# A change to a kernel

A Trainium2 kernel in raw Bass. Each change is traced through the code before it is run; then its result is given, and at the end why.

## The inputs

From the reference program:

~~~python
kernel_name = 'mk_conv_preact_d2_conv_nchw1024_40ef30'
~~~

The reference program's inputs, by name, type and shape:

~~~text
x: float32 [16, 1024, 64, 64]
L0_conv_w_qkv: float32 [768, 1024]
L0_conv_temperature: float32 [8, 1, 1]
L0_conv_w_proj: float32 [1024, 256]
L0_conv_bn_gamma: float32 [1024]
L0_conv_bn_beta: float32 [1024]
L1_conv_w1: float32 [32, 32]
L1_conv_b1: float32 [32]
L1_conv_gn_gamma: float32 [32]
L1_conv_gn_beta: float32 [32]
L1_conv_w_dw: float32 [32, 1, 3, 3]
L1_conv_b_dw: float32 [32]
L1_conv_w_pw: float32 [32, 32]
L1_conv_b_pw: float32 [32]
L1_conv_w_fp: float32 [32, 32]
L1_conv_b_fp: float32 [32]
~~~

## The kernel

This version passes the check below. Parts that the changes do not touch are left out, as marked.

~~~python
import math
from contextlib import ExitStack
import numpy as np
import concourse.bass as bass
from concourse import mybir
F32 = mybir.dt.float32
BF16 = mybir.dt.bfloat16
ALU = mybir.AluOpType
ACT = mybir.ActivationFunctionType
AX = mybir.AxisListType
B, CH, H, W = 16, 1024, 64, 64
PIX = H * W
P = 128
TPB = CH // P
NT = B * TPB
GC = 32
NG = P // GC
HEADS, DPH = 8, 32
TD = HEADS * DPH
PH = PW = 16
LOW = PH * PW
# ... lines 22 to 28 stand in the diff
    ang = 2 * math.pi * np.outer(k, k) / 64
# ... lines 30 to 52 left out
    for dh in (-1, 0, 1):
        for dw in (-1, 0, 1):
            for d in (-1, 0, 1):
                m = np.zeros((2, 64, 2, 64))
                for ho in range(2):
                    hi = ho + dh - 2 * d
# ... lines 59 to 83 left out
TAP_FILLS = [(0, 11), (11, 11), (22, 10)]
# ... lines 85 to 88 left out
        self.sem, self.names, self.pos = sem, names, 0
    def done(self, name):
        assert self.names[self.pos] == name, (self.names[self.pos], name)
        self.pos = (self.pos + 1) % len(self.names)
        return self.sem
    def at(self, i, name):
        return i * len(self.names) + self.names.index(name) + 1
def begun(i):
    return not isinstance(i, int) or i >= 0
def build(nc, a, out):
    ctx = ExitStack()
    x_tiles = a["x"].rearrange("b (t p) h w -> (b t) p (h w)", p=P)
# ... lines 101 to 106 stand in the diff
        def sem(name):
            return ctx.enter_context(nc.semaphore(name))
        def steps(name, names):
            return Steps(sem(name), names)
        bank = [ctx.enter_context(nc.psum_tensor(f"bank{k}", [P, 512], F32)) for k in range(8)]
        ident = sb("ident", P)
        gones = sb("group_ones", P)
        gsel = sb("group_sel", NG)
# ... lines 115 to 125 left out
        wptbd = sb("wptbd", P)
        colw = sb("colw", 16)
        B1, GAMMA, BETA, BDW, BPW, BFP = range(6)
# ... lines 129 to 135 stand in the diff
        consts = [(ident, "c_ident"), (gones, "c_group_ones"), (gsel, "c_group_sel"), (csel, "c_chan_sel"), (gcols, "c_group_cols"),
# ... lines 137 to 140 left out
        at = [0]
        def carve(cols, dt=F32, parts=P):
            n = cols if dt == F32 else cols // 2
            v = arena[0:parts, at[0]:at[0] + n]
            at[0] += n
            assert at[0] <= ARENA, at[0]
            return v if dt == F32 else v.bitcast(BF16)
# ... lines 148 to 169 left out
        at[0] = mark
# ... lines 171 to 178 left out
        at[0] = 0
        X = [carve(PIX) for _ in range(2)]
        YS = [carve(17 * P, BF16, 96).rearrange("p (i c) -> p i c", i=17) for _ in range(2)]
        GT = carve(PIX)
# ... lines 183 to 185 left out
        SQ = [carve(512) for _ in range(2)]
        SIG = [carve(1024) for _ in range(4)]
        TR = carve(2048)
# ... lines 189 to 195 stand in the diff
        EDGE = carve(6)
        POWER = carve(1)
        SHW = [carve(P) for _ in range(2)]
        PAR = [carve(32) for _ in range(2)]
        SM = carve(64)
# ... lines 201 to 203 left out
        ALT = [carve(64) for _ in range(2)]
        ALTT = carve(P, F32, 64)
# ... lines 206 to 218 stand in the diff
        scalar_squares = steps("scalar_squares", ["sq"])
        tensor_imagestats = steps("tensor_imagestats", ["stats"])
        vector_imagestats = steps("vector_imagestats", ["mean", "msq", "var0", "var", "rstd", "r16", "shift"]
# ... lines 222 to 236 left out
        tensor_bn = steps("tensor_bn", ["z", "mean", "sq"])
        scalar_bn = steps("scalar_bn", ["std"])
        vector_low = steps("vector_low", ["ob"] + [f"{n}{k}" for k in range(2)
# ... lines 240 to 246 stand in the diff
                   + ["pairs", "rows", "alt", "total", "mean", "msq", "var", "shift", "std", "offset", "r64", "altn", "gx", "cat"])
# ... lines 248 to 251 left out
        turned = sem("gx_in_dram")
        g2l = sem("rows_layout_landed")
# ... lines 254 to 260 stand in the diff
        tensor_spectrum = steps("tensor_spectrum", ["nyqt"] + [f"h{k}" for k in range(8)] + ["nyq"]
                                + [f"w{k}" for k in range(8)] + ["chan"])
        scalar_spectrum = steps("scalar_spectrum", ["nyqt"] + [f"h{k}" for k in range(8)] + ["nyqsq"]
# ... lines 264 to 271 stand in the diff
        block = ctx.enter_context(nc.Block())
        N_CONST = len(consts) + 7 + 8
        @block.sync
        def _(sp):
# ... lines 276 to 310 left out
            with sp.Fori(0, B) as b:
                for k in range(2):
                    for s in range(3):
                        sp.wait_ge(vector_low.sem, vector_low.at(b, ("hi", "mid", "lo")[s] + str(k)))
                        dst = low3[bass.ds(b * TPB, TPB), s]
                        dst = dst.rearrange("t q c -> q t c")
                        src = part[k][s].rearrange("p (t c) -> p t c", t=TPB)
                        sp.dma_start(dst[16 + k * P:16 + (k + 1) * P], src).then_inc(lows[k], 16)
                        if k == 0:
                            sp.dma_start(dst[0:16], src[0:16]).then_inc(lows[k], 16)
                        else:
# ... lines 322 to 331 stand in the diff
                    for r in range(2):
# ... lines 333 to 372 stand in the diff
            period(1, 1)
            with sp.Fori(1, NT // 2 - 1) as pr:
                period(2 * pr, 0)
# ... lines 376 to 381 left out
        def _(pool):
# ... lines 383 to 407 left out
                pool.wait_ge(vector_gate.sem, vector_gate.at(i, "gvar"))
# ... lines 409 to 415 left out
        def _(act):
# ... lines 417 to 424 left out
                        act.wait_ge(tensor_imagestats.sem, tensor_imagestats.at(b - 1, "stats"))
# ... lines 426 to 457 left out
            act.wait_ge(vector_setup.sem, vector_setup.at(0, "half1"))
            def front(i, u):
                act.wait_ge(vector_front.sem, vector_front.at(i, "add7"))
                if begun(i - 1):
                    act.wait_ge(tensor_front.sem, tensor_front.at(i - 1, "stats"))
                    act.wait_ge(scalar_gate.sem, scalar_gate.at(i - 1, "sq"))
                act.activation(JUNK, X[u], ACT.Square, accum_out=PAR[u][:, 1:2]).then_inc(scalar_front.done("sq"), 1)
            def gate(i, u):
# ... lines 466 to 475 stand in the diff
                act.activation(SM[:, 12:13], SM[:, 9:10], ACT.Exp, bias=SM[:, 10:11]).then_inc(scalar_gate.done("expcol"), 1)
            def taps2(i):
                for k, (c0, n) in enumerate(TAP_FILLS):
                    act.wait_ge(tensor_taps.sem, tensor_taps.at(i, f"t{k}"))
                    if k == 0:
                        if begun(i - 1):
                            act.wait_ge(tensor_back.sem, tensor_back.at(i - 1, "wmap"))
# ... lines 483 to 488 stand in the diff
                    act.wait_ge(tensor_spectrum.sem, tensor_spectrum.at(i - 1, "nyq"))
                act.activation(ALTT, bank[6][0:64, 384:512], ACT.Copy).then_inc(scalar_spectrum.done("nyqt"), 1)
            def rows_done(i, k):
                act.wait_ge(tensor_spectrum.sem, tensor_spectrum.at(i, f"h{k}"))
                if k == 0 and begun(i - 1):
# ... lines 494 to 500 stand in the diff
                act.activation(SQN, bank[6][:, 384:448], ACT.Square).then_inc(scalar_spectrum.done("nyqsq"), 1)
                for k in range(8):
                    act.wait_ge(tensor_spectrum.sem, tensor_spectrum.at(i, f"w{k}"))
                    if k >= 2:
                        act.wait_ge(vector_spectrum.sem, vector_spectrum.at(i, f"w{k - 2}"))
# ... lines 506 to 512 stand in the diff
                        act.activation(MAG[:, 0:1024], MAG[:, 0:1024], ACT.Sqrt).then_inc(scalar_spectrum.done("root0"), 1)
                act.wait_ge(vector_spectrum.sem, vector_spectrum.at(i, "w7"))
                act.activation(MAG[:, 1024:2048], MAG[:, 1024:2048], ACT.Sqrt).then_inc(scalar_spectrum.done("root1"), 1)
            def nyquist_root(i):
                act.wait_ge(vector_spectrum.sem, vector_spectrum.at(i, "nyq"))
                if begun(i - 1):
# ... lines 519 to 525 stand in the diff
                        if begun(i - 1):
# ... lines 527 to 534 stand in the diff
                                   scale=0.5).then_inc(scalar_back.done(f"mean{q}"), 1)
            def period(i, u, new=True):
                nyquist_turned(i)
                for k in range(8):
# ... lines 539 to 553 stand in the diff
                period(2 * pr, 0)
                period(2 * pr + 1, 1)
            period(NT - 2, 0)
            period(NT - 1, 1, new=False)
        @block.vector
        def _(dve):
            dve.wait_ge(cst, 16 * N_CONST)
            dve.memset(taps[:, :], 0.0).then_inc(vector_taps_zero.done("zero"), 1)
# ... lines 562 to 569 stand in the diff
            dve.reciprocal(cw[:, 34:35], cw[:, 40:41]).then_inc(vector_setup.done("rsum"), 1)
            dve.wait_ge(vector_setup.sem, vector_setup.at(0, "rsum"))
            dve.tensor_tensor(cw[:, 35:36], cw[:, 41:42], cw[:, 34:35], op=ALU.mult).then_inc(vector_setup.done("s1"), 1)
# ... lines 573 to 575 left out
            dve.tensor_scalar(cw[:, 52:61], wdw[:, :], cw[:, 42:43], None, ALU.mult).then_inc(vector_setup.done("wp9"), 1)
            dve.wait_ge(vector_setup.sem, vector_setup.at(0, "wp9"))
            dve.wait_ge(vector_taps_zero.sem, vector_taps_zero.at(0, "zero"))
            dve.tensor_tensor(taps[:, 0:36].rearrange("p (t g) -> p t g", g=NG),
                              cw[:, 52:61].unsqueeze(2).to_broadcast([P, 9, NG]),
                              gsel[:, :].unsqueeze(1).to_broadcast([P, 9, NG]), op=ALU.mult).then_inc(vector_setup.done("taps"), 1)
            dve.tensor_tensor(cw[:, 36:37], cw[:, 35:36], colw[:, BPW:BPW + 1], op=ALU.mult).then_inc(vector_setup.done("c0"), 1)
            dve.wait_ge(vector_setup.sem, vector_setup.at(0, "c0"))
            dve.scalar_tensor_tensor(cw[:, 43:44], colw[:, BDW:BDW + 1], cw[:, 42:43], cw[:, 36:37],
# ... lines 585 to 591 stand in the diff
                dve.wait_ge(xl[s % XR], 16 * (2 * b + s // XR + 1))
                dve.tensor_reduce(pooled[0][:, s, :].rearrange("p (r c) -> p r c", r=PH),
                                  xr[s % XR].rearrange("p (r a c e) -> p r c a e", r=PH, a=4, c=PW),
# ... lines 595 to 598 left out
                        dve.wait_ge(tensor_imagestats.sem, tensor_imagestats.at(b - 1, "stats"))
                dve.tensor_reduce(st[:, s:s + 1], pooled[0][:, s, :], axis=AX.X, op=ALU.add).then_inc(vector_pool.done("sum"), 1)
            def image1(b):
                dve.wait_ge(tensor_imagestats.sem, tensor_imagestats.at(b, "stats"))
                n = 1.0 / (GC * PIX)
                dve.tensor_scalar(gn[:, 0:8], bank[0][:, 0:8], n, None, ALU.mult).then_inc(vector_imagestats.done("mean"), 1)
                dve.wait_ge(vector_imagestats.sem, vector_imagestats.at(b, "mean"))
# ... lines 606 to 644 left out
                dve.wait_ge(vector_head.sem, vector_head.at(n, "rsum"))
# ... lines 646 to 719 left out
            def low(b):
                if begun(b - 1):
                    dve.wait_ge(tensor_low.sem, tensor_low.at(b - 1, "y1"))
                src = oall[:, :, b, :] if isinstance(b, int) else oall[:, :, bass.ds(b, 1), :].squeeze(2)
# ... lines 724 to 753 left out
# ... lines 754 to 761 stand in the diff
            def sums(i, u):
                dve.wait_ge(vector_front.sem, vector_front.at(i, "add7"))
                dve.tensor_reduce(EO.rearrange("p (h e) -> p h e", e=2), X[u].rearrange("p (h w e) -> p h e w", h=64, e=2),
# ... lines 765 to 774 left out
            def variance(i, u):
                par = PAR[u]
                dve.wait_ge(tensor_front.sem, tensor_front.at(i, "stats"))
                n = 1.0 / (GC * PIX)
                dve.tensor_scalar(par[:, 2:3], bank[7][:, 0:1], n, None, ALU.mult).then_inc(vector_front.done("mean"), 1)
                dve.wait_ge(vector_front.sem, vector_front.at(i, "mean"))
                dve.tensor_scalar(par[:, 3:4], par[:, 2:3], par[:, 2:3], -EPS, ALU.mult, ALU.add).then_inc(vector_front.done("msq"), 1)
                dve.wait_ge(vector_front.sem, vector_front.at(i, "msq"))
                dve.scalar_tensor_tensor(par[:, 4:5], bank[7][:, 1:2], n, par[:, 3:4], op0=ALU.mult,
                                         op1=ALU.subtract).then_inc(vector_front.done("var"), 1)
            def normalise(i, u):
                par = PAR[u]
                dve.wait_ge(pool_front.sem, pool_front.at(i, "rstd"))
                dve.scalar_tensor_tensor(par[:, 7:8], par[:, 2:3], -1.0, par[:, 6:7], op0=ALU.mult,
                                         op1=ALU.mult).then_inc(vector_front.done("shift"), 1)
                dve.tensor_tensor(par[:, 5:6], par[:, 4:5], par[:, 6:7], op=ALU.mult).then_inc(vector_front.done("std"), 1)
                dve.wait_ge(vector_front.sem, vector_front.at(i, "std"))
# ... lines 792 to 802 stand in the diff
                dve.wait_ge(vector_front.sem, vector_front.at(i, "cat"))
# ... lines 804 to 821 left out
                dve.tensor_reduce(SM[:, 7:8], FR[:, 16:25], axis=AX.X, op=ALU.add).then_inc(vector_gate.done("dw"), 1)
# ... lines 823 to 845 stand in the diff
                dve.tensor_scalar(SM[:, 3:4], SM[:, 2:3], SM[:, 2:3], -EPS, ALU.mult, ALU.add).then_inc(vector_gate.done("gmsq"), 1)
                dve.wait_ge(tensor_gate.sem, tensor_gate.at(i, "lrow"))
                dve.tensor_reduce(SM[:, 10:11], bank[7][:, 320:352], axis=AX.X, op=ALU.max,
                                  negate=True).then_inc(vector_gate.done("max"), 1)
            def weights(i):
                dve.wait_ge(vector_gate.sem, vector_gate.at(i, "gmsq"))
# ... lines 852 to 856 left out
                dve.wait_ge(vector_gate.sem, vector_gate.at(i, "rsum"))
                dve.wait_ge(pool_gate.sem, pool_gate.at(i, "rstd"))
                dve.tensor_tensor(SM[:, 14:15], SM[:, 12:13], SM[:, 13:14], op=ALU.mult).then_inc(vector_gate.done("s2"), 1)
# ... lines 860 to 868 left out
            def constant(i):
                dve.wait_ge(tensor_gate.sem, tensor_gate.at(i, "const"))
                dve.tensor_tensor(SM[:, 19:20], bank[7][:, 66:67], wts0[:, :], op=ALU.add).then_inc(vector_gate.done("kcon"), 1)
            def nyquist(i):
                dve.wait_ge(scalar_spectrum.sem, scalar_spectrum.at(i, "nyqsq"))
                dve.tensor_tensor(SQN[:, 1:32], SQN[:, 1:32], SQN[:, 33:64], op=ALU.add).then_inc(vector_spectrum.done("nyq"), 1)
            def squares(i, k):
                sign, half_, octet = k // 4, (k // 2) % 2, k % 2
                dve.wait_ge(scalar_spectrum.sem, scalar_spectrum.at(i, f"w{k}"))
                if k:
                    dve.wait_ge(vector_spectrum.sem, vector_spectrum.at(i, f"w{k - 1}"))
                elif begun(i - 1):
                    dve.wait_ge(tensor_spectrum.sem, tensor_spectrum.at(i - 1, "chan"))
                c = sign * 1024 + octet * 512
                dve.tensor_tensor(MAG[64 * half_:64 * half_ + 64, c:c + 512], SQ[k % 2][0:64, :], SQ[k % 2][64:128, :],
                                  op=ALU.add).then_inc(vector_spectrum.done(f"w{k}"), 1)
            def frequency_map(i):
                dve.wait_ge(tensor_spectrum.sem, tensor_spectrum.at(i, "chan"))
                if begun(i - 1):
                    dve.wait_ge(tensor_back.sem, tensor_back.at(i - 1, "fmap"))
                fm = bank[6][0:64, 128:256].rearrange("p (s j k) -> p s j k", s=2, j=2)
                dst = FM.rearrange("p (j f) -> p j f", j=2)
# ... lines 891 to 943 stand in the diff
                period(2 * pr, 0, pr)
                period(2 * pr + 1, 1, pr + 1)
            period(NT - 2, 0, NT // 2 - 1)
            period(NT - 1, 1, 0, new=False)
        @block.tensor
        def _(pe):
            mm = pe.matmul
# ... lines 951 to 958 stand in the diff
            mm(bank[0][:, 1:2], gones[:, :], cw[:, 43:44], start=True, stop=True).then_inc(tensor_setup.done("const"), 1)
            pe.wait_ge(vector_setup.sem, vector_setup.at(0, "argw"))
# ... lines 961 to 965 left out
                mm(bank[0][:, 0:16], gones[:, :], st, start=True, stop=True).then_inc(tensor_imagestats.done("stats"), 1)
# ... lines 967 to 984 left out
            def head1(b, h):
                n = b * TPB + h
                lo, o = 32 * (h % 4), h // 4
# ... lines 988 to 1048 left out
            ins.then_inc(tensor_bn.done("mean"), 1)
# ... lines 1050 to 1079 left out
            def stats(i, u):
                pe.wait_ge(vector_front.sem, vector_front.at(i, "total"))
                pe.wait_ge(scalar_front.sem, scalar_front.at(i, "sq"))
                if begun(i - 1):
                    pe.wait_ge(vector_gate.sem, vector_gate.at(i - 1, "kcon"))
                mm(bank[7][:, 0:2], gones[:, :], PAR[u][:, 0:2], start=True, stop=True).then_inc(tensor_front.done("stats"), 1)
            def gate(i, u):
                pe.wait_ge(vector_front.sem, vector_front.at(i, "cat"))
                mm(bank[7][:, 128:256], w1bd[:, :], CATS[u], start=True, stop=True).then_inc(tensor_gate.done("w1"), 1)
            def taps2(i, u, fills):
                pe.wait_ge(vector_front.sem, vector_front.at(i, "gx"))
                for k in fills:
                    c0, n = TAP_FILLS[k]
# ... lines 1093 to 1096 left out
                            pe.wait_ge(vector_back.sem, vector_back.at(i - 1, ("gsum", "wmap")[k]))
# ... lines 1098 to 1101 left out
            def pointwise(i):
                pe.wait_ge(vector_gate.sem, vector_gate.at(i, "dwb"))
                pe.wait_ge(scalar_gate.sem, scalar_gate.at(i, "sig"))
                mm(bank[7][:, 64:65], wptbd[:, :], SM[:, 8:9], start=True, stop=True).then_inc(tensor_gate.done("pw"), 1)
            def logits(i):
                pe.wait_ge(vector_gate.sem, vector_gate.at(i, "lsel"))
                mm(bank[7][:, 320:352], gones[:, :], FRL, start=True, stop=True).then_inc(tensor_gate.done("lrow"), 1)
            def constant(i):
                pe.wait_ge(vector_gate.sem, vector_gate.at(i, "kc"))
                mm(bank[7][:, 66:67], gcols[:, :], SM[:, 18:19], start=True, stop=True).then_inc(tensor_gate.done("const"), 1)
# ... lines 1112 to 1123 left out
                pe.wait_ge(vector_front.sem, vector_front.at(i, "altn"))
                if begun(i - 1):
                    pe.wait_ge(vector_back.sem, vector_back.at(i - 1, "fmap"))
# ... lines 1127 to 1130 left out
            def column_transform(i, k):
                ah = AH.rearrange("p (c k) -> p c k", k=64)
                sign, half_, octet = k // 4, (k // 2) % 2, k % 2
                if k < 2:
                    pe.wait_ge(scalar_spectrum.sem, scalar_spectrum.at(i, f"h{6 + k}"))
                else:
                    pe.wait_ge(scalar_spectrum.sem, scalar_spectrum.at(i, f"w{k - 2}"))
                c0 = 2 * (half_ * 16 + octet * 8)
                dst = bank[2 + k % 2][:, :].rearrange("p (c k) -> p c k", k=32)
                mm(dst, dft_w[:, 0:P], ah[:, c0:c0 + 16, sign:sign + 32], start=True, stop=False)
                mm(dst[:, :, 1 - sign:32 - sign], dft_w[:, (1 + sign) * P:(2 + sign) * P], ah[:, c0:c0 + 16, 33:64],
                   start=False, stop=True).then_inc(tensor_spectrum.done(f"w{k}"), 1)
            def channel_sum(i):
# ... lines 1144 to 1146 left out
                dst = bank[6][0:64, 128:256].rearrange("p (s k) -> p s k", s=2)
# ... lines 1148 to 1159 stand in the diff
                       start=(n == 0), stop=False)
                mm(bank[5][:, 0:128], TG, ident[:, :], start=False, stop=True).then_inc(tensor_back.done("wmap"), 1)
            def frequency_map(i):
                pe.wait_ge(vector_spectrum.sem, vector_spectrum.at(i, "fm1"))
                pe.wait_ge(scalar_spectrum.sem, scalar_spectrum.at(i, "nyqroot"))
                for k in range(2):
                    dst = bank[6][:, 64 * k:64 + 64 * k]
                    mm(dst, resize[:, k * P:(k + 1) * P], NYM, start=True, stop=False)
                    for j in range(2):
                        ins = mm(dst, resize_half[:, (2 * j + k) * P:(2 * j + k + 1) * P], FM[:, 64 * j:64 * j + 64],
# ... lines 1170 to 1176 stand in the diff
                    elif q < 4:
                        pe.wait_ge(scalar_spectrum.sem, scalar_spectrum.at(i, f"w{4 + q}"))
                    else:
                        pe.wait_ge(scalar_back.sem, scalar_back.at(i, f"sig{q - 4}"))
# ... lines 1181 to 1186 stand in the diff
                for k in range(8):
# ... lines 1188 to 1211 stand in the diff
                up(0, 0, k)
            stats(0, 0)
# ... lines 1214 to 1253 left out
~~~

## The check

Each version is built for the chip and then run in the instruction-level simulator with its race detector on. The run must end, and the outputs must be finite and agree with the reference within bounds. A version can fail by a data race, a semaphore race, a deadlock, NaN or inf, wrong values, a read of memory that it has not written, or a refusal by the build. The simulator fills memory that was never written with NaN and refuses most reads of bytes that still belong to an earlier tile. The race detector takes semaphore waits and drains, with what follows from them, as order. Queue order serves between TensorE's matmuls and transposes, except in the row-tile case below; on another engine it does not order a compute instruction's write after an earlier compute instruction's read, whatever the distance. It also counts as data races, when nothing orders them, two engines on one PSUM bank and 32-partition quadrant, reads included; two matmuls from different row tiles of one tiling mode into one bank and quadrant; and two Pool instructions in which different Q7 cores both read or both write the same 16 partitions, the cores being counted from each operand's start partition. A wait on an engine's compute instruction covers its earlier compute instructions. Most reads of SBUF or PSUM bytes last written under another tensor's name are refused, padding included.

## Change 1, to the kernel above

~~~diff
--- before.py
+++ after.py
@@ -22,7 +22,8 @@
 EPS = 1e-5
 KW = W // 2 + 1
 HH = H // 2
-ROW3 = 3 * PH
+PARTS = 3
+ARG_ROWS = PARTS * NG * (1 + PARTS)
 def constants():
     c = {}
     k = np.arange(64)
@@ -101,6 +102,7 @@
     out_tiles = out.rearrange("b (t p) h w -> (b t) p (h w)", p=P)
     low3 = nc.dram_tensor("low3", [NT, 3, 18 * PW, P], BF16, kind="Internal").ap()
     turn = nc.dram_tensor("turn", [2, P, PIX], F32, kind="Internal").ap()
+    map_turn = nc.dram_tensor("map_turn", [2, 3, NG, HH, P], BF16, kind="Internal").ap()
     with ctx:
         def sb(name, cols, dt=F32, parts=P):
             return ctx.enter_context(nc.sbuf_tensor(name, [parts, cols], dt))
@@ -129,7 +131,9 @@
         wdw = sb("wdw", 9)
         taps = sb("taps", P)
         half = sb("half", 2)
-        argw = sb("argw", P, F32, 8)
+        argw = sb("argw", P, BF16, ARG_ROWS)
+        fpw = sb("fpw", 4, BF16)
+        argw_t = sb("argw_t", ARG_ROWS)
         wts0 = sb("wts0", 1)
         beta_row = sb("beta_row", GC)
         cw = sb("cw", 64)
@@ -189,7 +193,7 @@
         JUNK = carve(PIX, BF16)
         TP = carve(9 * NG * 34).rearrange("p (t h g) -> p t h g", t=9, g=NG)
         TG = carve(NG * HH)
-        ROWS = carve(PIX, F32, 8)
+        ROWS = carve(PIX, BF16, ARG_ROWS)
         RC = carve(P)
         CATS = [carve(P) for _ in range(2)]
         FRL = carve(GC)
@@ -206,13 +210,14 @@
         SQN = carve(64)
         NYM = carve(64)
         FM = carve(P, F32, 64)
-        MAP = carve(2 * P).rearrange("p (m x) -> p m x", m=2)
+        MAP = carve(2 * PARTS * P, BF16).rearrange("p (m s x) -> p m s x", m=2, s=PARTS)
+        REST = [carve(P) for _ in range(2)]
         cst = sem("consts_landed")
         upl = sem("upmat_landed")
         zeroed = sem("tables_zeroed")
         blocks = sem("blocks_landed")
         xl = [sem(f"x_slot{k}_landed") for k in range(XR)]
-        vector_setup = steps("vector_setup", ["wfp", "sel", "selw", "max", "rsum", "s1", "p", "wp9", "taps", "c0", "c1", "wts0", "argw", "half0", "half1"])
+        vector_setup = steps("vector_setup", ["wfp", "sel", "hi", "hif", "r1", "mid", "midf", "lo", "selw0", "selw1", "selw2", "max", "rsum", "s1", "p", "wp9", "taps", "c0", "c1", "wts0", "argw", "half0", "half1"])
         scalar_setup = steps("scalar_setup", ["exprow", "expcol"])
         tensor_setup = steps("tensor_setup", ["argw", "p", "const"])
         vector_pool = steps("vector_pool", ["pool", "sum"])
@@ -240,7 +245,7 @@
                                             for n in ("mul0", "mul1", "add", "hi", "r1", "mid", "lo")])
         tensor_low = steps("tensor_low", ["y0", "y1"])
         lows = [sem(f"low_parts{k}_stored") for k in range(2)]
-        XL = [sem(f"tile_slot{k}_landed") for k in range(2)]
+        XL = [[sem(f"tile_slot{k}_quarter{q}_landed") for q in range(4)] for k in range(2)]
         YL = [sem(f"low_slot{k}_landed") for k in range(2)]
         tensor_front = steps("tensor_front", [f"up{q}" for q in range(8)] + ["stats"])
         vector_front = steps("vector_front", [f"add{q}" for q in range(8)]
@@ -254,7 +259,7 @@
         tensor_gate = steps("tensor_gate", ["w1", "pw", "lrow", "const"])
         scalar_gate = steps("scalar_gate", ["sig", "sq", "exprow", "expcol"])
         vector_gate = steps("vector_gate", ["tot", "edges0", "edges1", "f0", "f1", "corner", "fw", "dw",
-                                   "dwb", "x2m", "lsel", "gates", "t1", "gated", "gmean", "gmsq", "max", "gvar", "rsum", "s2",
+                                   "dwb", "gates", "t1", "x2m", "lsel", "gated", "gmean", "gmsq", "max", "gvar", "rsum", "s2",
                                    "sg", "alpha", "alg", "am", "kc", "kcon"])
         tensor_taps = steps("tensor_taps", ["t0", "t1", "t2"])
         scalar_taps = steps("scalar_taps", ["t0", "t1", "t2"])
@@ -264,8 +269,9 @@
                                 + [f"w{k}" for k in range(4)] + ["nyqroot0", "nyqroot", "w4", "w5", "root0", "w6", "w7", "root1"])
         vector_spectrum = steps("vector_spectrum", ["nyq"] + [f"w{k}" for k in range(8)] + ["fm0", "fm1"])
         tensor_back = steps("tensor_back", ["gsum", "wmap", "fmap"] + [f"arg{q}" for q in range(8)])
-        vector_back = steps("vector_back", ["gsum", "wmap", "fmap"] + [f"mul{q}" for q in range(4)])
+        vector_back = steps("vector_back", ["gsum", "whi", "wrest", "wmid", "wmap", "fhi", "frest", "fmid", "fmap"] + [f"mul{q}" for q in range(4)])
         scalar_back = steps("scalar_back", [f"sig{q}" for q in range(8)] + [f"mean{q}" for q in range(4)])
+        map_stored = sem("map_parts_stored")
         mapl = sem("map_rows_landed")
         stored = [sem(f"out_slot{k}_stored") for k in range(4)]
         pads = sem("pads_zeroed")
@@ -322,10 +328,7 @@
                             sp.dma_start(dst[272:288], src[112:128]).then_inc(lows[k], 16)
             sp.wait_ge(lows[0], 16 * (6 * B))
             sp.wait_ge(lows[1], 16 * (6 * B))
-            def load2(i, u):
-                if begun(i - 2):
-                    sp.wait_ge(vector_back.sem, vector_back.at(i - 2, "mul3"))
-                sp.dma_start(X[u], x_tiles[i]).then_inc(XL[u], 16)
+            def load_low(i, u):
                 if begun(i - 2):
                     sp.wait_ge(tensor_front.sem, tensor_front.at(i - 2, "up7"))
                 for s in range(3):
@@ -333,40 +336,58 @@
                         p0 = s * 32 + r * 16
                         sp.dma_start(YS[u][p0:p0 + 16], low3[i, s, r * 16:r * 16 + 272, :].rearrange(
                             "(k q) c -> q k c", q=16)).then_inc(YL[u], 16)
+            def load_quarter(i, u, q):
+                if begun(i - 2):
+                    sp.wait_ge(vector_back.sem, vector_back.at(i - 2, f"mul{q}"))
+                s = slice(q * 1024, (q + 1) * 1024)
+                sp.dma_start(X[u][:, s], x_tiles[i][:, s]).then_inc(XL[u][q], 16)
             def turn_out(i, u):
                 sp.wait_ge(vector_front.sem, vector_front.at(i, "gx"))
                 sp.dma_start(turn[u], X[u]).then_inc(turned, 16)
             def turn_in(i, u):
+                sp.wait_ge(turned, 16 * (i + 1))
                 if begun(i - 1):
                     sp.wait_ge(tensor_spectrum.sem, tensor_spectrum.at(i - 1, "h7"))
-                sp.wait_ge(turned, 16 * (i + 1))
                 for j in range(2):
                     sp.dma_start(G2[64 * j:64 * j + 64, :].rearrange("h (c w) -> h c w", c=64),
                                  turn[u, 64 * j:64 * j + 64, :].rearrange("c (h w) -> h c w", h=64)).then_inc(g2l, 16)
-            def rows2(i):
-                sp.wait_ge(vector_back.sem, vector_back.at(i, "fmap"))
-                if begun(i - 1):
+            def map_out(i, m):
+                sp.wait_ge(vector_back.sem, vector_back.at(i, ("wmap", "fmap")[m]))
+                if m == 0 and begun(i - 1):
+                    sp.wait_ge(mapl, 16 * ((1 + PARTS) * i))
+                for s in range(PARTS):
+                    sp.dma_start(map_turn[m, s].rearrange("g h x -> h g x"), MAP[:, m, s, :]).then_inc(map_stored, 16)
+            def map_in(i, m):
+                sp.wait_ge(map_stored, 16 * (2 * PARTS * i + PARTS * (1 + m)))
+                if m == 0 and begun(i - 1):
                     sp.wait_ge(tensor_back.sem, tensor_back.at(i - 1, "arg7"))
-                for m in range(2):
-                    for g in range(NG):
-                        r = NG * m + g
-                        sp.dma_start(ROWS[r:r + 1, :].rearrange("r (h x) -> r h x", h=HH),
-                                     MAP[g::NG, m, :]).then_inc(mapl, 16)
-            def store2(i, u):
+                n = PARTS * NG
+                for j in range((1, PARTS)[m]):
+                    r = n * (m + j)
+                    sp.dma_start(ROWS[r:r + n, :], map_turn[m].rearrange("s g h x -> (s g) (h x)")).then_inc(mapl, 16)
+            def store_quarter(i, q):
+                sp.wait_ge(scalar_back.sem, scalar_back.at(i, f"mean{q}"))
+                sp.dma_start(out_tiles[i][:, q * 1024:(q + 1) * 1024], SIG[q]).then_inc(stored[q], 16)
+            def period(i, u, new=True, load=True):
+                if load:
+                    load_low(i + 2, u)
+                map_out(i, 0)
+                if new:
+                    turn_out(i + 1, 1 - u)
+                map_in(i, 0)
+                if new:
+                    turn_in(i + 1, 1 - u)
+                map_out(i, 1)
+                map_in(i, 1)
+                if load:
+                    for q in range(4):
+                        load_quarter(i + 2, u, q)
                 for q in range(4):
-                    sp.wait_ge(scalar_back.sem, scalar_back.at(i, f"mean{q}"))
-                    sp.dma_start(out_tiles[i][:, q * 1024:(q + 1) * 1024], SIG[q]).then_inc(stored[q], 16)
-            def period(i, u, new=True, load=True):
-                if new:
-                    turn_out(i + 1, 1 - u)
-                rows2(i)
-                if new:
-                    turn_in(i + 1, 1 - u)
-                if load:
-                    load2(i + 2, u)
-                store2(i, u)
-            load2(0, 0)
-            load2(1, 1)
+                    store_quarter(i, q)
+            for u in range(2):
+                load_low(u, u)
+                for q in range(4):
+                    load_quarter(u, u, q)
             turn_out(0, 0)
             turn_in(0, 0)
             period(0, 0)
@@ -466,10 +487,11 @@
                 act.wait_ge(tensor_gate.sem, tensor_gate.at(i, "w1"))
                 act.activation(SHW[u], bank[7][:, 128:256], ACT.Tanh, bias=half[:, 0:1],
                                scale=0.5).then_inc(scalar_gate.done("sig"), 1)
-            def gate_stats(i, u):
+            def gate_stats(i):
                 act.wait_ge(vector_gate.sem, vector_gate.at(i, "gated"))
                 act.wait_ge(scalar_front.sem, scalar_front.at(i, "sq"))
                 act.activation(JUNK, GT, ACT.Square, accum_out=SM[:, 1:2]).then_inc(scalar_gate.done("sq"), 1)
+            def gate_softmax(i):
                 act.wait_ge(vector_gate.sem, vector_gate.at(i, "max"))
                 act.activation(FR, bank[7][:, 320:352], ACT.Exp, bias=SM[:, 10:11],
                                accum_out=SM[:, 11:12]).then_inc(scalar_gate.done("exprow"), 1)
@@ -483,6 +505,8 @@
                     act.activation(TP[:, :, 1 + c0:1 + c0 + n, :],
                                    bank[4 + k % 2][:, 0:36 * n].rearrange("p (c t g) -> p t c g", t=9, g=NG),
                                    ACT.Copy).then_inc(scalar_taps.done(f"t{k}"), 1)
+                    if k == 0:
+                        gate_stats(i)
             def nyquist_turned(i):
                 act.wait_ge(tensor_spectrum.sem, tensor_spectrum.at(i, "nyqt"))
                 if begun(i - 1):
@@ -494,7 +518,7 @@
                     act.wait_ge(tensor_spectrum.sem, tensor_spectrum.at(i - 1, "w7"))
                 act.activation(AH[:, k * 512:(k + 1) * 512], bank[2 + k % 2][:, :],
                                ACT.Copy).then_inc(scalar_spectrum.done(f"h{k}"), 1)
-            def spectrum(i):
+            def spectrum(i, u, new):
                 act.wait_ge(tensor_spectrum.sem, tensor_spectrum.at(i, "nyq"))
                 if begun(i - 1):
                     act.wait_ge(scalar_spectrum.sem, scalar_spectrum.at(i - 1, "nyqroot"))
@@ -506,7 +530,9 @@
                     elif begun(i - 1):
                         act.wait_ge(vector_spectrum.sem, vector_spectrum.at(i - 1, f"w{k + 6}"))
                     act.activation(SQ[k % 2], bank[2 + k % 2][:, :], ACT.Square).then_inc(scalar_spectrum.done(f"w{k}"), 1)
-                    if k == 3:
+                    if k == 1 and new:
+                        gate(i + 1, 1 - u)
+                    elif k == 3:
                         nyquist_root(i)
                     elif k == 5:
                         act.wait_ge(vector_spectrum.sem, vector_spectrum.at(i, "w3"))
@@ -519,7 +545,7 @@
                     act.wait_ge(tensor_back.sem, tensor_back.at(i - 1, "fmap"))
                 act.activation(NYM[:, 0:33], SQN[:, 0:33], ACT.Sqrt).then_inc(scalar_spectrum.done("nyqroot0"), 1)
                 act.activation(NYM[:, 33:64], SQN[:, 31:0:-1], ACT.Sqrt).then_inc(scalar_spectrum.done("nyqroot"), 1)
-            def back(i, u, new):
+            def back(i, u):
                 for q in range(8):
                     act.wait_ge(tensor_back.sem, tensor_back.at(i, f"arg{q}"))
                     if q % 2 == 0:
@@ -527,8 +553,6 @@
                             act.wait_ge(stored[q // 2], 16 * (i))
                     act.activation(SIG[q // 2][:, (q % 2) * 512:(q % 2 + 1) * 512], bank[q % 4][:, :], ACT.Tanh,
                                    bias=half[:, 1:2], scale=0.5).then_inc(scalar_back.done(f"sig{q}"), 1)
-                if new:
-                    gate_stats(i + 1, 1 - u)
                 for q in range(4):
                     act.wait_ge(vector_back.sem, vector_back.at(i, f"mul{q}"))
                     act.activation(SIG[q], SIG[q], ACT.Identity, bias=PAR[u][:, 2:3],
@@ -539,15 +563,15 @@
                     rows_done(i, k)
                 if new:
                     front(i + 1, 1 - u)
-                spectrum(i)
-                if new:
-                    gate(i + 1, 1 - u)
+                spectrum(i, u, new)
+                if new:
                     taps2(i + 1)
-                back(i, u, new)
+                    gate_softmax(i + 1)
+                back(i, u)
             front(0, 0)
             gate(0, 0)
             taps2(0)
-            gate_stats(0, 0)
+            gate_softmax(0)
             period(0, 0)
             period(1, 1)
             with act.Fori(1, NT // 2 - 1) as pr:
@@ -562,8 +586,22 @@
             dve.memset(cov, 0.0).then_inc(vector_cov_zero.done("zero"), 1)
             dve.tensor_reduce(cw[:, 32:33], cw[:, 0:32], axis=AX.X, op=ALU.add).then_inc(vector_setup.done("wfp"), 1)
             dve.wait_ge(vector_setup.sem, vector_setup.at(0, "wfp"))
-            dve.tensor_copy(cw[:, 44:48], gsel[:, :]).then_inc(vector_setup.done("sel"), 1)
-            dve.tensor_scalar(cw[:, 48:52], gsel[:, :], cw[:, 32:33], None, ALU.mult).then_inc(vector_setup.done("selw"), 1)
+            by_group = gsel[:, :].unsqueeze(1).to_broadcast([P, PARTS, NG])
+            aw = argw_t[:, :].rearrange("p (j s g) -> p j s g", j=1 + PARTS, s=PARTS)
+            dve.tensor_copy(aw[:, 0], by_group).then_inc(vector_setup.done("sel"), 1)
+            dve.tensor_copy(fpw[:, 0:1], cw[:, 32:33]).then_inc(vector_setup.done("hi"), 1)
+            dve.wait_ge(vector_setup.sem, vector_setup.at(0, "hi"))
+            dve.tensor_copy(cw[:, 44:45], fpw[:, 0:1]).then_inc(vector_setup.done("hif"), 1)
+            dve.tensor_tensor(cw[:, 47:48], cw[:, 32:33], fpw[:, 0:1], op=ALU.subtract).then_inc(vector_setup.done("r1"), 1)
+            dve.wait_ge(vector_setup.sem, vector_setup.at(0, "r1"))
+            dve.tensor_copy(fpw[:, 1:2], cw[:, 47:48]).then_inc(vector_setup.done("mid"), 1)
+            dve.wait_ge(vector_setup.sem, vector_setup.at(0, "mid"))
+            dve.tensor_copy(cw[:, 45:46], fpw[:, 1:2]).then_inc(vector_setup.done("midf"), 1)
+            dve.tensor_tensor(cw[:, 46:47], cw[:, 47:48], fpw[:, 1:2], op=ALU.subtract).then_inc(vector_setup.done("lo"), 1)
+            dve.wait_ge(vector_setup.sem, vector_setup.at(0, "lo"))
+            for j in range(PARTS):
+                dve.tensor_scalar(aw[:, 1 + j], by_group, cw[:, 44 + j:45 + j], None,
+                                  ALU.mult).then_inc(vector_setup.done(f"selw{j}"), 1)
             dve.tensor_reduce(cw[:, 33:34], beta_row[:, :], axis=AX.X, op=ALU.max,
                               negate=True).then_inc(vector_setup.done("max"), 1)
             dve.wait_ge(scalar_setup.sem, scalar_setup.at(0, "expcol"))
@@ -585,7 +623,7 @@
                                      op0=ALU.mult, op1=ALU.add).then_inc(vector_setup.done("c1"), 1)
             dve.wait_ge(tensor_setup.sem, tensor_setup.at(0, "const"))
             dve.tensor_copy(wts0[:, :], bank[0][:, 1:2]).then_inc(vector_setup.done("wts0"), 1)
-            dve.tensor_copy(argw[:, :], bank[0][0:8, 128:256]).then_inc(vector_setup.done("argw"), 1)
+            dve.tensor_copy(argw[:, :], bank[0][0:ARG_ROWS, 128:256]).then_inc(vector_setup.done("argw"), 1)
             dve.tensor_scalar(half[:, 0:1], colw[:, B1:B1 + 1], 0.5, None, ALU.mult).then_inc(vector_setup.done("half0"), 1)
             dve.tensor_scalar(half[:, 1:2], colw[:, BFP:BFP + 1], 0.5, None, ALU.mult).then_inc(vector_setup.done("half1"), 1)
             def pool1(b, s):
@@ -754,8 +792,9 @@
             dve.memset(EDGE, 0.0).then_inc(vector_pads.done("edge"), 1)
             dve.memset(ALG, 0.0).then_inc(vector_pads.done("alpha"), 1)
             def add_low(i, u, n):
-                dve.wait_ge(XL[u], 16 * (n + 1))
                 for q in range(8):
+                    if q % 2 == 0:
+                        dve.wait_ge(XL[u][q // 2], 16 * (n + 1))
                     dve.wait_ge(tensor_front.sem, tensor_front.at(i, f"up{q}"))
                     s = slice(q * 512, q * 512 + 512)
                     dve.tensor_tensor(X[u][:, s], X[u][:, s], bank[q % 2][:, :], op=ALU.add).then_inc(vector_front.done(f"add{q}"), 1)
@@ -792,11 +831,12 @@
                 dve.tensor_scalar(par[:, 9:10], par[:, 5:6], 2.0, 1.0, ALU.mult, ALU.add).then_inc(vector_front.done("offset"), 1)
                 dve.tensor_scalar(par[:, 8:9], par[:, 6:7], 1.0 / 64, None, ALU.mult).then_inc(vector_front.done("r64"), 1)
                 dve.wait_ge(vector_front.sem, vector_front.at(i, "r64"))
-                dve.tensor_scalar(ALT[u], ALT[u], par[:, 6:7], None, ALU.mult).then_inc(vector_front.done("altn"), 1)
+                dve.tensor_scalar(ALT[u], ALT[u], par[:, 6:7], 0.125, ALU.mult, ALU.mult).then_inc(vector_front.done("altn"), 1)
                 dve.tensor_scalar(X[u], X[u], par[:, 6:7], par[:, 7:8], ALU.mult, ALU.add).then_inc(vector_front.done("gx"), 1)
                 if begun(i - 2):
                     dve.wait_ge(tensor_gate.sem, tensor_gate.at(i - 2, "w1"))
                 dve.tensor_scalar(CATS[u], RC, par[:, 8:9], par[:, 7:8], ALU.mult, ALU.add).then_inc(vector_front.done("cat"), 1)
+            ggrid = GT.rearrange("p (h w) -> p h w", h=64)
             def filter_mean(i, u):
                 cat = CATS[u]
                 grid = X[u].rearrange("p (h w) -> p h w", h=64)
@@ -823,23 +863,25 @@
                 dve.wait_ge(vector_gate.sem, vector_gate.at(i, "dw"))
                 dve.tensor_scalar(SM[:, 8:9], SM[:, 7:8], 1.0 / 64, colw[:, BDW:BDW + 1], ALU.mult,
                                   ALU.add).then_inc(vector_gate.done("dwb"), 1)
-            def gate(i, u):
+            def logits(i):
                 dve.wait_ge(tensor_gate.sem, tensor_gate.at(i, "pw"))
                 dve.tensor_tensor(SM[:, 9:10], bank[7][:, 64:65], colw[:, BPW:BPW + 1], op=ALU.add).then_inc(vector_gate.done("x2m"), 1)
                 dve.wait_ge(vector_gate.sem, vector_gate.at(i, "x2m"))
                 dve.tensor_scalar(FRL, csel[:, :], SM[:, 9:10], None, ALU.mult).then_inc(vector_gate.done("lsel"), 1)
+            def gate_columns(i, u):
                 dve.wait_ge(scalar_gate.sem, scalar_gate.at(i, "sig"))
                 dve.tensor_scalar(SHW[u], SHW[u], 0.5, 0.5, ALU.mult, ALU.add).then_inc(vector_gate.done("gates"), 1)
                 dve.wait_ge(vector_gate.sem, vector_gate.at(i, "gates"))
                 if begun(i - 1):
                     dve.wait_ge(tensor_back.sem, tensor_back.at(i - 1, "gsum"))
                 grid = X[u].rearrange("p (h w) -> p h w", h=64)
-                ggrid = GT.rearrange("p (h w) -> p h w", h=64)
                 dve.tensor_tensor(ggrid, grid, SHW[u][:, 64:128].unsqueeze(1).to_broadcast([P, 64, 64]),
                                   op=ALU.mult).then_inc(vector_gate.done("t1"), 1)
+            def gate_rows(i, u):
                 dve.wait_ge(vector_gate.sem, vector_gate.at(i, "t1"))
                 dve.scalar_tensor_tensor(ggrid, ggrid, 1.0, SHW[u][:, 0:64].unsqueeze(2).to_broadcast([P, 64, 64]),
                                          op0=ALU.mult, op1=ALU.mult, accum_out=SM[:, 0:1]).then_inc(vector_gate.done("gated"), 1)
+            def gate_small(i):
                 dve.wait_ge(vector_gate.sem, vector_gate.at(i, "gated"))
                 dve.tensor_scalar(SM[:, 2:3], SM[:, 0:1], 1.0 / PIX, None, ALU.mult).then_inc(vector_gate.done("gmean"), 1)
                 dve.wait_ge(vector_gate.sem, vector_gate.at(i, "gmean"))
@@ -891,53 +933,82 @@
                 dve.tensor_copy(dst[:, :, 0:32], fm[:, 0]).then_inc(vector_spectrum.done("fm0"), 1)
                 dve.tensor_copy(dst[:, :, 32:64], fm[:, 1, :, ::-1]).then_inc(vector_spectrum.done("fm1"), 1)
                 dve.wait_ge(tensor_back.sem, tensor_back.at(i, "fmap"))
-                dve.tensor_copy(MAP[:, 1, :], bank[6][:, 0:128]).then_inc(vector_back.done("fmap"), 1)
-            def weight_map(i):
+                src = bank[6][:, 0:128]
+                dve.tensor_copy(MAP[:, 1, 0, :], src).then_inc(vector_back.done("fhi"), 1)
+                dve.wait_ge(vector_back.sem, vector_back.at(i, "fhi"))
+                dve.tensor_tensor(REST[1], src, MAP[:, 1, 0, :], op=ALU.subtract).then_inc(vector_back.done("frest"), 1)
+                dve.wait_ge(vector_back.sem, vector_back.at(i, "frest"))
+                dve.tensor_copy(MAP[:, 1, 1, :], REST[1]).then_inc(vector_back.done("fmid"), 1)
+                dve.wait_ge(vector_back.sem, vector_back.at(i, "fmid"))
+                dve.tensor_tensor(MAP[:, 1, 2, :], REST[1], MAP[:, 1, 1, :], op=ALU.subtract).then_inc(vector_back.done("fmap"), 1)
+            def group_sum(i):
                 dve.wait_ge(tensor_back.sem, tensor_back.at(i, "gsum"))
                 if begun(i - 1):
                     dve.wait_ge(tensor_back.sem, tensor_back.at(i - 1, "wmap"))
                 dve.tensor_copy(TG, bank[4][:, 0:128]).then_inc(vector_back.done("gsum"), 1)
+            def weight_map(i):
                 dve.wait_ge(tensor_back.sem, tensor_back.at(i, "wmap"))
                 dve.wait_ge(vector_gate.sem, vector_gate.at(i, "kcon"))
                 if begun(i - 1):
-                    dve.wait_ge(mapl, 16 * (8 * i))
-                dve.tensor_scalar(MAP[:, 0, :], bank[5][:, 0:128], SM[:, 19:20], None, ALU.add).then_inc(vector_back.done("wmap"), 1)
+                    dve.wait_ge(map_stored, 16 * (2 * PARTS * i))
+                src, k = bank[5][:, 0:128], SM[:, 19:20]
+                dve.tensor_scalar(MAP[:, 0, 0, :], src, k, None, ALU.add).then_inc(vector_back.done("whi"), 1)
+                dve.wait_ge(vector_back.sem, vector_back.at(i, "whi"))
+                dve.scalar_tensor_tensor(REST[0], src, k, MAP[:, 0, 0, :], op0=ALU.add,
+                                         op1=ALU.subtract).then_inc(vector_back.done("wrest"), 1)
+                dve.wait_ge(vector_back.sem, vector_back.at(i, "wrest"))
+                dve.tensor_copy(MAP[:, 0, 1, :], REST[0]).then_inc(vector_back.done("wmid"), 1)
+                dve.wait_ge(vector_back.sem, vector_back.at(i, "wmid"))
+                dve.tensor_tensor(MAP[:, 0, 2, :], REST[0], MAP[:, 0, 1, :], op=ALU.subtract).then_inc(vector_back.done("wmap"), 1)
             def multiply(i, u):
                 for q in range(4):
                     dve.wait_ge(scalar_back.sem, scalar_back.at(i, f"sig{2 * q + 1}"))
                     dve.scalar_tensor_tensor(SIG[q], SIG[q], PAR[u][:, 9:10], X[u][:, q * 1024:(q + 1) * 1024],
                                              op0=ALU.add, op1=ALU.mult).then_inc(vector_back.done(f"mul{q}"), 1)
             def period(i, u, n, new=True):
+                constant(i)
                 if new:
                     add_low(i + 1, 1 - u, n)
-                weights(i)
-                constant(i)
-                if new:
                     sums(i + 1, 1 - u)
+                group_sum(i)
+                if new:
+                    variance(i + 1, 1 - u)
                 weight_map(i)
+                if new:
+                    normalise(i + 1, 1 - u)
                 nyquist(i)
                 squares(i, 0)
                 squares(i, 1)
                 if new:
-                    variance(i + 1, 1 - u)
+                    filter_mean(i + 1, 1 - u)
                 squares(i, 2)
+                if new:
+                    gate_columns(i + 1, 1 - u)
                 squares(i, 3)
                 if new:
-                    normalise(i + 1, 1 - u)
-                for k in range(4, 8):
-                    squares(i, k)
-                if new:
-                    filter_mean(i + 1, 1 - u)
+                    logits(i + 1)
+                squares(i, 4)
+                if new:
+                    gate_rows(i + 1, 1 - u)
+                squares(i, 5)
+                squares(i, 6)
+                squares(i, 7)
+                if new:
+                    gate_small(i + 1)
                 frequency_map(i)
                 if new:
-                    gate(i + 1, 1 - u)
+                    weights(i + 1)
                 multiply(i, u)
             add_low(0, 0, 0)
             sums(0, 0)
             variance(0, 0)
             normalise(0, 0)
             filter_mean(0, 0)
-            gate(0, 0)
+            gate_columns(0, 0)
+            logits(0)
+            gate_rows(0, 0)
+            gate_small(0)
+            weights(0)
             period(0, 0, 0)
             period(1, 1, 1)
             with dve.Fori(1, NT // 2 - 1) as pr:
@@ -951,8 +1022,8 @@
             pe.wait_ge(cst, 16 * N_CONST)
             pe.wait_ge(upl, 16 * 1)
             pe.wait_ge(blocks, 16 * (3 * NG))
-            pe.wait_ge(vector_setup.sem, vector_setup.at(0, "selw"))
-            mm(bank[0][0:8, 128:256], cw[:, 44:52], ident[:, :], start=True, stop=True).then_inc(tensor_setup.done("argw"), 1)
+            pe.wait_ge(vector_setup.sem, vector_setup.at(0, "selw2"))
+            mm(bank[0][0:ARG_ROWS, 128:256], argw_t[:, :], ident[:, :], start=True, stop=True).then_inc(tensor_setup.done("argw"), 1)
             pe.wait_ge(vector_setup.sem, vector_setup.at(0, "s1"))
             mm(bank[0][:, 0:1], wpbd[:, :], cw[:, 35:36], start=True, stop=True).then_inc(tensor_setup.done("p"), 1)
             pe.wait_ge(vector_setup.sem, vector_setup.at(0, "c1"))
@@ -1148,12 +1219,13 @@
                 for c in range(16):
                     ins = mm(dst, spread[:, 64 - 2 * c:P - 2 * c], mag[:, :, c, :], start=(c == 0), stop=(c == 15))
                 ins.then_inc(tensor_spectrum.done("chan"), 1)
-            def weight_map(i):
+            def group_sum(i):
                 pe.wait_ge(vector_gate.sem, vector_gate.at(i, "alg"))
                 pe.wait_ge(scalar_taps.sem, scalar_taps.at(i, "t2"))
                 for c in range(32):
                     ins = mm(bank[4][:, NG * c:NG * c + P], GT[:, c * P:(c + 1) * P], ALG, start=True, stop=True)
                 ins.then_inc(tensor_back.done("gsum"), 1)
+            def weight_map(i):
                 pe.wait_ge(vector_back.sem, vector_back.at(i, "gsum"))
                 for n, (tap, d) in enumerate(SHIFT_PLAN):
                     mm(bank[5][:, 0:128], TP[:, tap, 1 + d:33 + d, :], shifts[:, n * P:(n + 1) * P],
@@ -1170,7 +1242,7 @@
                                  start=False, stop=(j == 1))
                 ins.then_inc(tensor_back.done("fmap"), 1)
             def arguments(i, new):
-                pe.wait_ge(mapl, 16 * (8 * (i + 1)))
+                pe.wait_ge(mapl, 16 * ((1 + PARTS) * (i + 1)))
                 for q in range(8):
                     if q < 2:
                         pe.wait_ge(vector_front.sem, vector_front.at(i + 1 if new else i, f"add{6 + q}"))
@@ -1181,6 +1253,7 @@
                     mm(bank[q % 4][:, :], argw[:, :], ROWS[:, q * 512:(q + 1) * 512], start=True,
                        stop=True).then_inc(tensor_back.done(f"arg{q}"), 1)
             def period(i, u, n, new=True):
+                constant(i)
                 if new:
                     pe.wait_ge(YL[1 - u], 16 * (6 * (n + 1)))
                 nyquist_turn(i, u)
@@ -1188,24 +1261,25 @@
                     row_transform(i, k)
                     if new:
                         up(i + 1, 1 - u, k)
-                constant(i)
+                group_sum(i)
+                if new:
+                    stats(i + 1, 1 - u)
                 weight_map(i)
                 nyquist(i)
-                column_transform(i, 0)
-                column_transform(i, 1)
-                if new:
-                    stats(i + 1, 1 - u)
-                for k in range(2, 8):
+                for k in range(8):
                     column_transform(i, k)
-                if new:
-                    gate(i + 1, 1 - u)
+                    if new and k == 1:
+                        gate(i + 1, 1 - u)
+                    elif new and k == 3:
+                        pointwise(i + 1)
+                    elif new and k == 5:
+                        logits(i + 1)
+                if new:
                     taps2(i + 1, 1 - u, (0,))
                 channel_sum(i)
                 frequency_map(i)
                 if new:
-                    pointwise(i + 1)
                     taps2(i + 1, 1 - u, (1, 2))
-                    logits(i + 1)
                 arguments(i, new)
             pe.wait_ge(YL[0], 16 * 6)
             for k in range(8):
~~~

### Trace

1. The hunks in order.
- Constants: `ROW3` goes; `PARTS = 3`, `ARG_ROWS = 3*4*4 = 48`.
- New DRAM tensor `map_turn` [2,3,4,32,128] bf16.
- `argw` becomes bf16 [48,128]; new `fpw`, `argw_t`.
- `ROWS` becomes bf16 on 48 partitions; `MAP` bf16 [m,s,x]; new `REST`.
- Step lists `vector_setup`, `vector_gate`, `vector_back` change; `XL` is split per quarter; new `map_stored`.
- SP: `load_low`, `load_quarter`, `map_out`, `map_in`, `store_quarter`, new period order.
- ScalarE: `gate_stats` moves into `taps2`; `gate_softmax` split off; `gate(i + 1)` moves into `spectrum` at k == 1 (reads bank 7).
- VectorE: three-part split of the weight and of both maps; `altn` gains a factor 0.125; `gate` split; period reordered.
- TensorE: `argw` transpose; `group_sum` split; `stats`, `gate`, `pointwise`, `logits`, `constant` moved (all bank 7).

2. Arena space. `ROWS` shrinks from 4096 to 2048 words; `MAP` grows from 256 to 384; `REST` adds 256. These carves shrink in total.

3. Setup. `aw[:, 0]` fills columns 0:12 of `argw_t`, `selw0..2` fill 12:48, and TensorE waits for `selw2`, which covers the earlier VectorE writes. `hif` is read by `selw0` after the wait on `lo`, a later instruction. The matmul output is 48 partitions of bank 0, copied whole into `argw`. `done` order sel, hi, hif, r1, mid, midf, lo, selw0–2 matches the list.

4. DMA counts. `map_stored` gains 6×16 per tile. `map_in(0, 0)` waits 48, when only three stores are issued; `map_in(0, 1)` waits 96; tile 1 waits 144 and 192. SP issues no later store before each wait, so the count is exact. `mapl` gains 1 + 3 loads per tile: TensorE waits 64(i+1), `map_out(i, 0)` waits 64i. `map_in(i, 0)` waits for `arg7` of i−1, so later loads cannot fill the earlier count. VectorE's `map_stored >= 96 i` precedes its own `wmap`, which gates the next stores. Rows: m=0 writes 0:12; m=1, j=0..2 writes 12:24, 24:36, 36:48, matching `aw`. All 48 rows are written before the read.

5. Step order on VectorE. `vector_gate`: filter_mean (…dwb), gates, t1, x2m, lsel, gated, gmean, gmsq, max, then `weights` (gvar…kc), then `kcon` at the start of the next period. That matches the list. `vector_back`: gsum, whi…wmap, fhi…fmap, mul: matches.

6. Bank 7, spectrum phase of period 0 (new tile 1). TensorE order: ct0, ct1, `gate` (writes 128:256), ct2, ct3, `pointwise`, ct4, ct5, `logits`. Can ScalarE's `sig` read meet the `pw` write? `pointwise` holds `pe.wait_ge(scalar_gate.sem, ... "sig")`. VectorE's `x2m` read follows `pw`; TensorE's `logits` waits for `lsel`, issued after `x2m`. `max` waits for `lrow`, `exprow` for `max`. `constant` waits `kc`, behind `rsum`, whose wait on ScalarE lies in omitted lines. `stats(i+1)` waits `kcon` of i; `gate` waits `cat`, after `var`. The printed chain holds.

7. Does the interleave deadlock? ScalarE after w1 waits `w1` of tile 1; TensorE gives it after ct1 once `cat` arrives; VectorE's `normalise` precedes `nyquist`, so `cat` needs nothing from the spectrum. `pointwise` needs `dwb` (filter_mean, after squares 0 and 1, which need ScalarE w0, w1) and `sig`. VectorE `logits` sits after squares(3): ScalarE w3 needs ct3, issued before `pointwise`. ct4 needs ScalarE w2 only. TensorE `logits` after ct5 needs `lsel`, given before squares(4). `gate_small` needs `lrow`, available. No cycle here.

8. Back phase. ScalarE `taps2(1)` k=0 waits t0, then `gate_stats` waits `gated`, given before squares(5). k=1 waits t1, which TensorE issues after `frequency_map`; that needs `fm1`, from VectorE after `gate_small`, and `chan` needs the roots already done. TensorE fill 1 waits `wmap` of tile 0, early in the period. VectorE `weights(1)` needs `exprow`, after t2; TensorE issues t2 before `arguments`. `multiply` follows. SP: `map_out(0,1)` waits `fmap`, issued before `weights`. `load_quarter(2, 0, q)` waits `mul{q}`; stores follow; `mean{q}` needs only `mul{q}`. `turn_in(1)` waits h7 of tile 0. All waits resolve.

9. The moved `gate_stats`. `SM[:, 1:2]` and `JUNK`: the `JUNK` overwrite is covered by the wait on `scalar_front` `sq`; `front(i)` waits `scalar_gate` `sq` of i−1, now earlier. `GT` rewrite waits `gsum` of i−1, which followed `alg` and `scalar_taps` t2, itself after `gate_stats` on ScalarE, so the ScalarE read is covered too.

10. `SM[:, 19:20]`: `kcon` writes at period start, `weight_map` waits `kcon`. The next write comes after the waits on `wrest` and `wmid`. `REST[0]` and `REST[1]` are rewritten a period later, behind waits on later steps of the same engine. `MAP[:, 1]` is rewritten after the `map_stored` wait in the same period's `weight_map`. Each split instruction has at most one PSUM tensor input.

11. `X[u]` reload. `load_quarter(i+2)` waits `mul{q}` of i. `turn_out(i)` read `X[u]`; SP waited `turned` in `turn_in(i)` earlier. TensorE's taps read precedes `arg`, `sig` and `mul`. Covered. Bank 6: `fhi`, `frest` read 0:128; `nyquist_turn(i+1)` waits `vector_back` `fmap`, still the last step of that chain. Bank 4 is rewritten by taps after `gsum` and by nothing earlier.

12. The bf16 `arguments` matmul. Both operands are bf16, 48 rows, output fp32 in one bank: legal per the Trainium skill's "TensorE: Matmul & The Clock Gate". The three parts sum to the fp32 value closely; the products hi/mid/lo × hi/mid/lo all appear.

13. The factor on `altn`. Before: `ALT * rstd`. After: `ALT * rstd * 0.125`. Does another hunk compensate? The constants hunk alters only `ROW3`; no DFT table, `resize` table, `SQN` or `NYM` line changes; the map split is value-preserving (step 12). `ALT` goes through `nyquist_turn` into `ALTT`, the `nyq` matmul into `bank[6][:, 384:448]`, `Square` into `SQN`, the add, `Sqrt` into `NYM`. All of that is homogeneous of degree one, so `NYM` is one eighth of its earlier value. `mm(dst, resize[:, k * P:(k + 1) * P], NYM, start=True, stop=False)` adds it to the frequency map next to the unscaled `FM` terms. The map enters the gate argument of every channel, and the Nyquist line enters the whole map. Since the earlier kernel matched the reference with factor 1, all pixels now receive a magnitude short by seven eighths of its Nyquist term, for all 128 tiles. The values stay finite. The tolerance is not printed.

14. Weighing. No race, semaphore miscount or cycle shows in the printed lines; several deciding waits (taps fills, `weights`, `filter_mean`, `nyquist`) are omitted, so a race there remains possible, and strided DMA in `map_out` is the riskiest new access, closed by the `mapl` and `map_stored` waits. The scale on `altn` is certain on every schedule and uncompensated. The forecast is a run that ends with finite but wrong values.

Verdict before the run: it gives wrong values (chance of passing: 17 in 100).

### Result

The version failed with a data race.

~~~text
RaceCondition: Serialization hazard (Vector (DVE) instruction with SBUF inputs in different quadrants then Vector (DVE) read through the second SBUF read interface): the earlier instruction is DVE instruction #1694 and engine DVE is only synchronized with DVE instructions through #1693 when the current instruction issues; the earlier instruction's two SBUF tensor inputs start in different quadrants (groups of 32 partitions), the current one has two SBUF tensor inputs or may run in a two-port perf mode (trn2: and reads a quadrant of the earlier one's second input), and the engine does not wait until it is empty before any instruction after the earlier one, the current one included: it can hang.
Earlier instruction:
I-3165 : DVE TensorTensor wait:S[vector_spectrum]>=2 out=[dt.float32@arena_set+23168:[[46000, 64], [1, 512]]] in=[dt.float32@arena_set+25216:[[46000, 64], [1, 512]], dt.float32@arena_set+2969216:[[46000, 64], [1, 512]]] op=AluOpType.add  update:S[vector_spectrum]++1
Current instruction:
I-3169 : DVE TensorCopy out=[dt.float32@arena_set+37738:[[46000, 128], [-2, 2]]] in=[dt.float32@arena_set+37576:[[46000, 128], [63, 2]]]  update:S[vector_gate]++1
~~~

## Trying a fix

The message pairs two DVE instructions. The earlier, #1694 (I-3165), waits for `vector_spectrum` >= 2, which is `w0`, so it is `squares(i, 1)`. Its inputs `SQ[1][0:64, :]` and `SQ[1][64:128, :]` start in different quadrants. The current one, I-3169, is a `TensorCopy` over 128 partitions, likely an edge copy of `filter_mean`, and may run in a two-port mode. DVE is synchronized only through #1693. The change set this off by putting `filter_mean(i + 1, 1 - u)` directly after `squares(i, 1)`; the wait on `cat` names an earlier instruction. A repair needs a wait on `w1` between them. The same slip follows `squares(i, 4)`: `gate_rows` waits only for the older `t1`, then reads `ggrid` and `SHW[u]`. Squares 2, 3 and 7 write from partition 64, so the next output at partition 0 is held.

~~~diff
--- before.py
+++ after.py
@@ -981,4 +981,5 @@
                 squares(i, 1)
                 if new:
+                    dve.wait_ge(vector_spectrum.sem, vector_spectrum.at(i, "w1"))
                     filter_mean(i + 1, 1 - u)
                 squares(i, 2)
@@ -990,4 +991,5 @@
                 squares(i, 4)
                 if new:
+                    dve.wait_ge(vector_spectrum.sem, vector_spectrum.at(i, "w4"))
                     gate_rows(i + 1, 1 - u)
                 squares(i, 5)
~~~

Each added wait names the square just issued, so DVE has finished it before the next read through the second interface. No count changes, and both increments are already on their way, so no deadlock arises. Squares 0, 5 and 6 are followed by a square that waits for them. The remaining risk is the factor 0.125 on `altn`: unprinted table scales decide whether it corrects or damages the Nyquist line, and the race could have hidden wrong values. Chance of passing: 66 in 100.

The patched version passed the check.

The run confirms that the patched version passes, with the 0.125 on `altn` kept within the check's bounds; the patched version was not run on a chip. The waits on `w1` and `w4` cure the fault and give up only VectorE's freedom to start the following block before the add ends. The reported copy stands in left-out lines, so its place rests on the message, which gives its operands and its step on `vector_gate`. The wait before `gate_rows` was not tested alone, so its need rests on the rule and not on a run. No other printed place needs mending.

## Why change 1 failed

The Trainium skill's "VectorE: DVE Perf Modes" gives the rule: behind an instruction with two SBUF inputs in different quadrants, a wait on it or a drain must come before a read of its second input's quadrants through the second interface, or an instruction after it, the reader included, must be held. In the old order `variance` followed `squares(i, 1)`. Its first instruction takes its tensor input from PSUM, and the wait on `mean` behind it covers the add. `squares(i, 4)` was followed by a square that waits for it. By that page a chip can hang (not run).

The trace in hindsight. Step 7 walked `squares` and `filter_mean` only for cycles: "`pointwise` needs `dwb` (filter_mean, after squares 0 and 1, which need ScalarE w0, w1)". No step asked what now follows each add on VectorE, although the wait on `w{k - 1}` stands only inside the next `squares`.

Step 13 concluded that pixels "receive a magnitude short by seven eighths". The patched version keeps the 0.125 and passes. The step was right that no other hunk offsets the factor. It was wrong to take the pass of the earlier kernel as proof that factor 1 is the exact one, and to expect a difference beyond a tolerance that is not printed. The runs show only that the check accepts both factors; which is nearer to the reference cannot be told from the printed lines. Step 14 was wrong to let that scale decide and to forecast wrong values. It was also wrong that no race shows in the printed lines, since `gate_rows` behind `squares(i, 4)` is printed.

To carry over. When a change alters what follows a VectorE instruction whose two SBUF inputs start in different quadrants, check what comes before any later VectorE read through the second interface that shares a quadrant with its second input. That read is the second SBUF input of a two-input instruction, or the input of one in a two-port mode. A wait that covers the earlier instruction or a drain must come before it, or an instruction after the earlier one, the reader included, must be held.
